# A change to a kernel

A Trainium2 kernel in raw Bass. Each change is traced through the code before it is run; then its result is given, and at the end why.

## The inputs

From the reference program:

~~~python
kernel_name = 'mk_conv_preact_d1_conv_nchw256_ec19a6'
_drawn_inputs = setup_inputs
def setup_inputs(seed: int = 0):
    np.random.seed(seed)
    _w = jnp.asarray
    def _rec_inputs():
        import jax
        import jax.numpy as jnp
        _gk = jax.random.key(seed)
        x = -0.0002422 + 1 * jax.random.normal(jax.random.fold_in(_gk, 1), (16, 256, 80, 80), jnp.float32)
        return x
    x = _rec_inputs()
    def _L0_conv_setup():
        import jax, jax.numpy as jnp
        import numpy as np
        NUM_HEADS = 8
        key = jax.random.key(seed)
        ks = jax.random.split(key, 6)
        B, C, H, W = (16, 256, 80, 80)
        N = H * W
        x = jax.random.normal(ks[0], (B, C, H, W), dtype=jnp.float32)
        qkv_w = jax.random.normal(ks[1], (3 * C, C), dtype=jnp.float32) * C ** (-0.5)
        qkv_b = jax.random.normal(ks[2], (3 * C,), dtype=jnp.float32) * 0.02
        pos_enc = jax.random.normal(ks[3], (1, N, C), dtype=jnp.float32) * 0.02
        proj_w = jax.random.normal(ks[4], (C, C), dtype=jnp.float32) * C ** (-0.5)
        proj_b = jax.random.normal(ks[5], (C,), dtype=jnp.float32) * 0.02
        return {'x': x, 'qkv_w': qkv_w, 'qkv_b': qkv_b, 'pos_enc': pos_enc, 'proj_w': proj_w, 'proj_b': proj_b}
    _L0_conv_all = _L0_conv_setup()
    _L0_conv_in = {k: v for k, v in _L0_conv_all.items() if k in ('qkv_w', 'qkv_b', 'pos_enc', 'proj_w', 'proj_b', )}
    del _L0_conv_all
    return {
        "x": x,
        "L0_conv_qkv_w": _L0_conv_in["qkv_w"],
        "L0_conv_qkv_b": _L0_conv_in["qkv_b"],
        "L0_conv_pos_enc": _L0_conv_in["pos_enc"],
        "L0_conv_proj_w": _L0_conv_in["proj_w"],
        "L0_conv_proj_b": _L0_conv_in["proj_b"],
    }
def setup_inputs(seed=0):
    import zlib
    import numpy as np
    out = dict(_drawn_inputs(seed))
    spreads = {}
    factors = {'L0_conv_pos_enc': 8.0, 'L0_conv_proj_b': 2.705}
    for name, (base, spread) in spreads.items():
        noise = np.random.default_rng([zlib.crc32(name.encode()), seed]).standard_normal(out[name].shape)
        drawn = base * np.exp(spread * noise) if base else spread * noise
        out[name] = jnp.asarray(drawn.astype(out[name].dtype))
    for name, factor in factors.items():
        out[name] = (out[name] * factor).astype(out[name].dtype)
    return out
~~~

## The kernel

This version passes the check below. Parts that the changes do not touch are left out, as marked.

~~~python
from contextlib import ExitStack
import numpy as np
import concourse.bass as bass
from concourse import mybir
B, C, H, W = 16, 256, 80, 80
N = H * W
HEADS = 8
HD = C // HEADS
P = 128
CC = C // P
GROUP = C // 32
BLK = 512
HALF = BLK // 2
TILES = HALF // P
NBLK = 1 + N // BLK
LAST = NBLK - 1
NHB = N // HALF
HPC = P // HD
GRP1 = 16
QSLOTS = 13
WIN = 12
GN_EPS = 1e-5
Z_EPS = 1e-6
def build(nc, x, wqk_d, wv_d, pw_d, bq_d, bk_d, bv_d, pb_d, pos, ident_d, gavg_d, hmask_d, bmask_d, esel_d, posb_d, y):
    F32 = mybir.dt.float32
    F32R = mybir.dt.float32r
    ALU = mybir.AluOpType
    ACT = mybir.ActivationFunctionType
    AX = mybir.AxisListType
    ctx = ExitStack()
    with ctx:
        def sb(name, shape, dt=F32):
            return ctx.enter_context(nc.sbuf_tensor(name, shape, dt))
        def ps(name, shape):
            return ctx.enter_context(nc.psum_tensor(name, shape, F32))
        def sem(name):
            return ctx.enter_context(nc.semaphore(name))
# ... lines 38 to 53 left out
        uhl = sb("uhl", [P, 2, CC, BLK], F32R)
        wqk = sb("wqk", [P, 2, CC, 2 * C], F32R)
        wv = sb("wv", [P, CC, C])
        pw = sb("pw", [P, CC, C])
# ... lines 58 to 61 left out
        mt = sb("mt", [P, CC, C])
        kvm = sb("kvm", [P, CC, P])
        swin = sb("swin", [P, CC, WIN + 32])
        ident = sb("ident", [P, P])
        gavg = sb("gavg", [P, P])
        hmask = sb("hmask", [P, HPC])
        consts = sb("consts", [P, 3])
        ones, zeps, halves3 = consts[:, 0:1], consts[:, 1:2], consts[:, 2:3]
        biases = sb("biases", [P, 3, CC])
        bq, bv, pb = (biases[:, i, :] for i in range(3))
        ksc = sb("ksc", [P, CC])
        stats = sb("stats", [P, CC, NBLK, 6])
        mv = sb("mv", [P, CC, 2])
        landing = sb("landing", [P, 1])
        gmean = sb("gmean", [P, CC])
        gdev = sb("gdev", [P, CC])
        gvar = sb("gvar", [P, CC])
        gtmp = sb("gtmp", [P, CC])
        grs = sb("grs", [P, CC])
        rstd = sb("rstd", [P, CC])
        nbias = sb("nbias", [P, CC])
        banks8 = ps("banks8", [P, 8, BLK])
        psG = banks8[:, 0:2, :]
        psX = banks8[:, 2:5, :]
        psT = banks8[:, 5, :]
        psK = banks8[:, 6:8, :]
        pairs = (psK, banks8[:, 4:6, :])
        zd = nc.dram_tensor("z_rows", (2, P, BLK), F32, kind="Internal").ap()
        zd_tail = nc.dram_tensor("z_tail_rows", (HPC * CC, HALF), F32, kind="Internal").ap()
        g_loaded = sem("g_loaded")
        w_loaded = sem("w_loaded")
        late_loaded = sem("late_loaded")
        x_last = [sem(f"x_last{i}") for i in range(8)]
        y_last = [sem(f"y_last{i}") for i in range(8)]
        z_last = [sem(f"z_last{i}") for i in range(5)]
        x_first = [sem(f"x_first{i}") for i in range(4)]
        xs_landed = [sem(f"xs_landed{i}") for i in range(3)]
        xa_landed = [sem(f"xa_landed{i}") for i in range(3)]
        xr_landed = [sem(f"xr_landed{i}") for i in range(4)]
        y_stored = [sem(f"y_stored{i}") for i in range(4)]
        pos_landed = [sem(f"pos_landed{i}") for i in range(3)]
        pos_stored = [sem(f"pos_stored{i}") for i in range(3)]
        pos_added = sem("pos_added")
        w_high = sem("w_high")
        xh_first = sem("xh_first")
        xn_half = sem("xn_half")
        warm_ready = sem("warm_ready")
        w_low = sem("w_low")
        bvm_ready = sem("bvm_ready")
        bpb_done = sem("bpb_done")
        setup_done = sem("setup_done")
        first_stats = sem("first_stats")
        stats_done = sem("stats_done")
        gn_step = sem("gn_step")
        gn_mean = sem("gn_mean")
        gn_var = sem("gn_var")
        gn_spread = sem("gn_spread")
        gn_sqrt = sem("gn_sqrt")
        gn_newton = sem("gn_newton")
        gn_ready = sem("gn_ready")
        xn_ready = sem("xn_ready")
        xh_ready = sem("xh_ready")
# ... lines 124 to 160 left out
        out_ready = sem("out_ready")
        def by_head(flat):
            return flat.rearrange("p (g h d) -> p g d h", h=HPC, d=HD)
        def by_part(flat):
            return flat.rearrange("p (g d h) -> p g d h", h=HPC, d=HD)
        pos_raw = xr[:, 1:3].rearrange("p s c n -> p (s c) n")
        wqk_raw = xr[:, 0]
# ... lines 168 to 175 left out
        def in_bank(bank):
            return bank.rearrange("p (c n) -> p c n", c=CC)
        def size(t):
            return HALF if t == LAST else BLK
        def tokens(t):
            return bass.ds(t * BLK, size(t))
        def x_part(b, t):
            return x[b, :, :, tokens(t)].rearrange("c p n -> p c n")
        def halves(t):
            return (2 * t,) if t == LAST else (2 * t, 2 * t + 1)
        def tail_or(tail, ring, t, slots):
            return tail if t == LAST else ring[:, t % slots]
        def xs_of(t):
            return tail_or(xs_tail[:], xs, t, 2)
        def xa_of(t):
            return tail_or(xa_tail[:], xa, t, 2)
        def xr_of(t):
            return tail_or(xr_tail[:], xr, t, 3)
# ... lines 194 to 197 left out
        def last_slot(t):
            return 7 if t == LAST else t % 7
        def last_no(t):
            return 16 if t == LAST else 16 * (t // 7 + 1)
        def res_of(n, t):
            return last_of(t) if n == B - 1 else xr_of(t)
        def hl_of(t):
            return tail_or(hl_tail[:], hl, t, 4)
        def q_of(n, t):
            if (n, t) == (B - 1, LAST - 1):
                return posb[:, 0:CC]
            return q_tail[:, n % 2] if t == LAST else q[:, ((NBLK - 1) * n + t) % QSLOTS]
        def q_gone(n, t):
            return (n - 2, LAST) if t == LAST else divmod((NBLK - 1) * n + t - QSLOTS, NBLK - 1)
        def xn_of(n, t):
            return xn[:, (NBLK * n + t) % 2, :, 0:size(t)]
        def par(n, h):
            return (NHB * n + h) % 2
        def zb_of(t):
            return zb[:, t % 2, :, 0:size(t)]
        def half_no(n, h):
            return NHB * n + h + 1
        def blk_no(n, t):
            return NBLK * n + t + 1
        def two_no(n, t, m):
            return CC * (NBLK * n + t) + m + 1
        def landed2(n, t):
            return 16 * (n + 1) if t == LAST else 16 * ((NBLK - 1) // 2 * n + t // 2 + 1)
        def landed3(n, t):
            return 16 * (n + 1) if t == LAST else 16 * ((NBLK - 1) // 3 * n + t // 3 + 1)
        def pos_slot(n, h):
            return (NHB * n + h) % 3
        def pos_no(n, h):
            return 16 * ((NHB * n + h) // 3 + 1)
        def zb_no(n, t):
            return 16 * ((NBLK - 1) // 2 * n + t // 2 + 1)
        def slot2(t):
            return 2 if t == LAST else t % 2
        def slot3(t):
            return 3 if t == LAST else t % 3
        def wait(eng, s, v):
            if v > 0:
                eng.wait_ge(s, v)
        def first(n):
            return n == 0
# ... lines 243 to 256 left out
        def q_at(n, t):
            return (n, t - 2) if t >= 2 else (n - 1, t + NBLK - 2)
        def has_q(n, t):
            return n > 0 or t >= 2
        def stats_at(n, t):
            if first(n):
                plan = ((0, 1), (2, 3), (4, 5), (6,), (7,), (8,), (9,), (10,), (11, 12))
            else:
                plan = ((5,), (), (6,), (), (7,), (8,), (9,), (10, 11), (12,))
            ahead = ((0,), (1, 2), (3,), (4,))
            found = [(n + 1, s) for s in plan[t]] if t < 9 else [(n + 2, s) for s in ahead[t - 9]]
            return [(sn, s) for sn, s in found if sn < B]
        block = ctx.enter_context(nc.Block())
        @block.sync
        def _(sp):
            early = [(wqk_raw, wqk_d.rearrange("c p n -> p c n")), (ident[:], ident_d),
                     (bq[:], bq_d.rearrange("(h d) c -> d h c", h=HPC))]
            late = [(wv[:], wv_d.rearrange("c p n -> p c n")), (pw[:], pw_d.rearrange("c p n -> p c n")), (bmask, bmask_d),
                    (hmask[:], hmask_d.rearrange("(h d) x -> d h x", h=HPC)), (bv[:], bv_d), (pb[:], pb_d)]
            def load_xa(n, t):
                sp.dma_start(xa_of(t), x_part(n, t)).then_inc(xa_landed[slot2(t)], 16)
            def load_xs(n, t):
                sp.dma_start(xs_of(t), x_part(n, t)).then_inc(xs_landed[slot2(t)], 16)
            def load_last(t):
                s = last_slot(t)
                if t in (4, 5, 6):
                    sp.wait_ge(y_stored[t - 4], landed3(B - 2, t + 5))
                elif 7 <= t < LAST:
                    sp.wait_ge(y_last[s], last_no(t) - 16)
                sp.dma_start(last_of(t), x_part(B - 1, t)).then_inc(x_last[s], 16)
            def store_last(t):
# ... lines 288 to 385 left out
            def step(n, t):
                if has_zb(n, t):
                    load_xr(*zb_at(n, t))
                next_pos(n, 2 * t)
                if t != 1 and has_zb(n, t):
                    load_zb(*zb_at(n, t))
                for sn, s in stats_at(n, t):
                    next_xs(sn, s)
                if t == 5 and n + 1 < B:
                    wait(sp, stats_done, NBLK * n)
                    load_xs(n + 1, LAST)
                if n == B - 1 and t == 1:
                    sp.wait_ge(stats_done, NBLK * (B - 1))
                    for i in (0, 1, LAST):
                        load_last(i)
                if t == 1 and not first(n):
                    store_z(n - 1, 0)
                if first(n) and t == 3:
                    load_xa(1, 0)
                    load_xa(1, 1)
                if t == 8 and not first(n):
                    wait(sp, xn_ready, NBLK * n)
                    load_xa(n, LAST)
                if not first(n) and t < LAST:
                    next_xa(n, t + 1)
                elif n + 1 < B and t == LAST:
                    next_xa(n + 1, 0)
                if t < LAST:
                    next_pos(n, 2 * t + 1)
                if has_out(n, t) and (n, t) != (B - 1, LAST):
                    store_y(*out_of(n, t))
                if t == 1 and not first(n):
                    load_zb(n - 1, 0)
                if t == 5 and not first(n):
                    store_z(n - 1, 1)
            def batch(n):
                for t in range(NBLK):
                    step(n, t)
            for t in range(NBLK):
                if t >= 4:
                    sp.wait_ge(x_first[t % 4], 16 * (t // 4))
                sp.dma_start(q_of(0, t), x_part(0, t)).then_inc(x_first[t % 4], 16)
                if t == 3:
                    sp.dma_start(gavg[:], gavg_d).then_inc(g_loaded, 16)
            for dst, src in early:
                sp.dma_start(dst, src).then_inc(w_loaded, 16)
            for i in range(TILES):
                sp.dma_start(bk_b[:, i, :], bk_d.partition_broadcast(P)).then_inc(w_loaded, 16)
            for h in range(4):
                load_raw(h)
            for dst, src in late:
                sp.dma_start(dst, src).then_inc(late_loaded, 16)
            for t in range(2):
                load_xs(1, t)
            for n in range(B):
                if n == 1:
                    sp.wait_ge(setup_done, 1)
                    sp.wait_ge(w_low, 1)
                batch(n)
            load_xr(B - 2, LAST)
# ... lines 446 to 476 left out
        def _(pe):
            mm = nc.tensor.matmul
            def gn_group_mean(n):
                pe.wait_ge(g_loaded, 16)
                if n == 1:
                    pe.wait_ge(setup_done, 1)
                pe.wait_ge(gn_step, 4 * n + 1)
                mm(psX[:, 1, 0:CC], gavg[:], mv[:, :, 0], start=True, stop=True).then_inc(gn_mean, 1)
            def gn_group_var(n):
                pe.wait_ge(gn_spread, n + 1)
                mm(psX[:, 1, 0:CC], gavg[:], gvar[:], start=True, stop=True).then_inc(gn_var, 1)
            def transpose_and_k(n, h):
                t, tok = h // 2, h % 2 * HALF
# ... lines 490 to 500 left out
                if first(n) and h == 0:
                    pe.wait_ge(w_low, 1)
                wait(pe, kr_ready, half_no(n, h) - 2)
                for i in range(TILES):
# ... lines 505 to 594 left out
            def out_step(n, t, u):
                on, ot = out_of(n, t)
                qn, qt = q_at(n, t)
                def bank_free(m):
# ... lines 599 to 602 left out
                    elif ot != LAST:
# ... lines 604 to 606 left out
                        elif ot == 7 and on + 2 < B:
                            pe.wait_ge(gn_step, 4 * (on + 2) + 2)
                        elif ot == 8 and on + 2 < B:
                            pe.wait_ge(gn_step, 4 * (on + 2) + 3)
                output(on, ot, u, psX[:, 0:2], bank_free)
            def step(n, t):
                transpose_and_k(n, 2 * t)
                if t:
                    gram(n, 2 * t - 1)
                elif not first(n):
                    gram(n - 1, NHB - 1)
                if (n, t) == (B - 1, LAST):
                    return
                if has_q(n, t):
                    query_a(n, t)
                if has_out(n, t):
                    out_step(n, t, uhl)
                if t < LAST:
                    transpose_and_k(n, 2 * t + 1)
                    if t == 0 and not first(n):
                        wait(pe, out_ready, two_no(n - 2, LAST - 2, CC - 1))
                        key_sums(n - 1, psX[:, 1])
                    gram(n, 2 * t)
                if has_q(n, t):
                    query_b(n, t)
                if t == 0 and not first(n):
                    kv_product(n - 1, psX[:, 1])
                    pe.wait_ge(q_saved, two_no(*q_at(n, t), 0))
                    denominators(n - 1, 0, psX[:, 2])
                if t == 1 and not first(n):
                    wait(pe, out_ready, two_no(n - 2, LAST - 1, CC - 1))
                    m_product(n - 1, psX[:, 1])
                if t == 2 and not first(n):
                    pe.wait_ge(q_saved, two_no(*q_at(n, t), 0))
                    denominators(n - 1, 1, psX[:, 2])
                if first(n) and t == 6:
                    bias_product()
                if t in (9, 10) and n + 1 < B:
                    if not first(n):
                        on, ot = out_of(n, t)
                        pe.wait_ge(out_ready, two_no(on, ot, CC - 1))
                    if t == 9:
                        gn_group_mean(n + 1)
                    else:
                        gn_group_var(n + 1)
            def batch(n):
                for t in range(NBLK):
                    step(n, t)
# ... lines 655 to 659 left out
            def finish(n):
                q2, q1, q0 = LAST - 2, LAST - 1, LAST
                def free(s, v):
                    return lambda: pe.wait_ge(s, v)
                def out_left(t, u, free0, free1):
                    output(n - 2, t, u, psX[:, 0:2], lambda m: (free0, free1)[m]())
                pe.wait_ge(q_saved, two_no(n - 1, q2 - 1, 0))
                query(n - 1, q2, 0, 2)
                gram(n - 1, NHB - 1)
                pe.wait_ge(q_saved, two_no(n - 1, q2 - 1, 1))
                query(n - 1, q2, 1, 0)
                key_sums(n - 1, psT)
                pe.wait_ge(q_saved, two_no(n - 1, q2, 0))
                query(n - 1, q1, 0, 2)
                pe.wait_ge(kr_ready, NHB * n)
                denominators(n - 1, 0, psK[:, 0, :])
                query_to(n - 1, q1, 1, psK[:, 1, :])
                pe.wait_ge(q_saved, two_no(n - 1, q1, 0))
                for m in range(CC):
                    query_to(n - 1, q0, m, psX[:, 2, m * HALF:(m + 1) * HALF])
                out_left(q2 - 1, uhl, free(q_saved, two_no(n - 1, q2, 1)), free(out_ready, two_no(n - 2, q2 - 2, 1)))
                kv_product(n - 1, psT)
                denominators(n - 1, 1, psK[:, 1, :])
                out_left(q2, hl[:, 0], free(out_ready, two_no(n - 2, q2 - 1, 0)), free(out_ready, two_no(n - 2, q2 - 1, 1)))
                m_product(n - 1, psT)
                out_left(q1, hl[:, 1], free(out_ready, two_no(n - 2, q2, 0)), free(out_ready, two_no(n - 2, q2, 1)))
                out_left(q0, uhl, free(out_ready, two_no(n - 2, q1, 0)), lambda: None)
                for t in range(NBLK):
                    def bank_free(m):
                        if t == 0 and m == 0:
                            pe.wait_ge(gt_ready, n)
                        elif t == 1:
                            pe.wait_ge(out_ready, two_no(n - 2, LAST, 1) if m == 0 else two_no(n - 2, q1, 1))
                        elif t > 1:
                            pe.wait_ge(out_ready, two_no(n - 1, t - 2, m))
                    output(n - 1, t, u_last_of[t % 7], psX[:, 0:2] if t % 2 else psG, bank_free)
            def keep_running(k):
                for _ in range(k):
                    mm(psK[:, 1, 0:C], kvm[:, 0, :], kvm[:].rearrange("p c n -> p (c n)"), start=True, stop=True)
            pe.wait_ge(warm_ready, 1)
            pe.wait_ge(first_stats, NBLK - 3)
            keep_running(5)
            gn_group_mean(0)
            keep_running(2)
            gn_group_var(0)
            keep_running(6)
            pe.wait_ge(w_loaded, 16 * 5)
            for n in range(B):
                batch(n)
            finish(B)
        @block.vector
        def _(dve):
            v = nc.vector
            def gn_channels(n):
                dve.wait_ge(first_stats, NBLK)
                wait(dve, stats_done, NBLK * n)
                v.memset(landing[:], 0.0)
                for c in range(CC):
                    last = v.bn_aggr(mv[:, c, :], stats[:, c, :, :].rearrange("p t s -> p (t s)"))
                last.then_inc(gn_step, 1)
            def gn_offsets(n):
                dve.wait_ge(gn_mean, n + 1)
                dve.wait_ge(gn_step, 4 * n + 1)
                v.tensor_scalar(gmean[:], psX[:, 1, 0:CC], -1.0, None, ALU.mult)
                v.tensor_tensor(gdev[:], mv[:, :, 0], psX[:, 1, 0:CC], ALU.subtract).then_inc(gn_step, 1)
            def gn_variance(n):
                dve.wait_ge(gn_var, n + 1)
                v.tensor_scalar(gvar[:], psX[:, 1, 0:CC], GN_EPS, None, ALU.add)
                v.tensor_scalar(gdev[:], psX[:, 1, 0:CC], GN_EPS, -0.5, ALU.add, ALU.mult).then_inc(gn_step, 1)
            def gn_inverse(n):
                dve.wait_ge(gn_sqrt, n + 1)
                v.reciprocal(grs[:], gtmp[:]).then_inc(gn_step, 1)
            def block_stats(n, t):
                if t == 0:
                    dve.wait_ge(gn_step, 4 * (n - 1) + 1)
                dve.wait_ge(xs_landed[slot2(t)], landed2(n - 1, t))
                for c in range(CC):
                    last = v.bn_stats(stats[:, c, t, :], xs_of(t)[:, c, :])
                last.then_inc(stats_done, 1)
            def x_low_t(n, h):
                hp = par(n, h)
                dve.wait_ge(xth_ready, half_no(n, h))
                v.tensor_tensor(xt[:, hp, 1, :, :].rearrange("p i n -> p (i n)"), psT,
                                xt[:, hp, 0, :, :].rearrange("p i n -> p (i n)"), ALU.subtract).then_inc(xtl_ready, 1)
            def key_add(n, h):
                s = pos_slot(n, h)
                if first(n):
                    dve.wait_ge(pos_added, h + 1)
                else:
                    dve.wait_ge(pos_landed[s], pos_no(n, h) - 16 * len(range(s, NHB, 3)))
                dve.wait_ge(k_done, half_no(n, h))
                v.tensor_tensor(psK[:, par(n, h), :], psK[:, par(n, h), :], posb[:, s, :], ALU.add).then_inc(kt_ready, 1)
            def key_low(n, h):
                hp = par(n, h)
                dve.wait_ge(kh_ready, half_no(n, h))
                v.scalar_tensor_tensor(out=kk[:, hp, :, 1, :], in0=psK[:, hp, :].rearrange("p (i n) -> p i n", i=TILES),
                                       scalar=0.0, in1=kk[:, hp, :, 0, :].bitcast(F32),
                                       op0=ALU.max, op1=ALU.subtract).then_inc(kl_ready, 1)
            def residual(n, t, banks):
                k = size(t)
                if n == B - 1:
                    dve.wait_ge(x_last[last_slot(t)], last_no(t))
                else:
                    dve.wait_ge(xr_landed[slot3(t)], landed3(n, t))
                for m in range(CC):
                    dve.wait_ge(o_done, two_no(n, t, CC - 1 if t == LAST else m))
                    src = banks[:, 0, m * HALF:m * HALF + k] if t == LAST else banks[:, m, 0:k]
                    xs_ = res_of(n, t)[:, m, :]
                    v.scalar_tensor_tensor(out=xs_, in0=src, scalar=pb[:, m:m + 1], in1=xs_,
                                           op0=ALU.add, op1=ALU.add).then_inc(out_ready, 1)
            def g_total(n):
                dve.wait_ge(gl_copied, n + 1)
                v.tensor_tensor(mt[:], psG[:, :, 0:C], mt[:], ALU.add).then_inc(gt_ready, 1)
            def key_scale(n, bank):
                dve.wait_ge(ksum_done, n + 1)
                v.tensor_tensor(swin[:, :, WIN:WIN + CC * HPC].rearrange("p c (h x) -> p c h x", x=CC)[:, :, :, 0], hmask[:].unsqueeze(1).broadcast_to([P, CC, HPC]),
                                bank[:, 0:CC].unsqueeze(2).broadcast_to([P, CC, HPC]),
                                ALU.mult).then_inc(swin_ready, 1)
                v.tensor_copy(ksc[:], bank[:, 0:CC]).then_inc(ksc_ready, 1)
            def kv_masked(n, bank):
                dve.wait_ge(kv_done, n + 1)
                kvt = bank[:, 0:CC * P].rearrange("p (c n) -> p c n", c=CC)
                for h in range(HPC):
                    d = slice(h * HD, (h + 1) * HD)
                    last = v.tensor_copy(kvm[d].rearrange("p c (d h) -> p c d h", h=HPC)[:, :, :, h],
                                         kvt[d].rearrange("p c (d h) -> p c d h", h=HPC)[:, :, :, h])
                last.then_inc(kvm_ready, 1)
            def m_total(n, bank, total):
                dve.wait_ge(m_done, n + 1)
                for c in range(CC):
                    last = v.scalar_tensor_tensor(out=total[:, c, :], in0=bpb[:, c, :], scalar=ksc[:, c:c + 1],
                                                  in1=bank[:, c * C:(c + 1) * C], op0=ALU.mult, op1=ALU.add)
                last.then_inc(m_sum, 1)
            def m_low(n, total):
                dve.wait_ge(mh_ready, n + 1)
                mw = mhl_last if n == B - 1 else mhl
                v.tensor_tensor(mw[:, 1, :, :], total, mw[:, 0, :, :], ALU.subtract).then_inc(ml_ready, 1)
            def invert(n, g, parts=(0, 1)):
                dve.wait_ge(zt_ready, 2 * n + g + 1)
                for i in parts:
                    v.reciprocal(zt[:, g, i * HALF:(i + 1) * HALF], zt[:, g, i * HALF:(i + 1) * HALF]).then_inc(rc_ready, 1)
            def step(n, t):
                junction = not first(n)
                if t == 1 and junction:
                    kv_masked(n - 1, psX[:, 1])
                x_low_t(n, 2 * t)
                key_add(n, 2 * t)
                if t == 1 and junction:
                    invert(n - 1, 0)
                if t == 2 and junction:
                    m_total(n - 1, psX[:, 1], in_bank(psX[:, 1]))
                for sn, s in stats_at(n, t):
                    block_stats(sn, s)
                key_low(n, 2 * t)
                if t == 0 and junction:
                    g_total(n - 1)
                if t == 11 and n + 1 < B:
                    gn_inverse(n + 1)
                if has_out(n, t) and (n, t) != (B - 1, LAST):
                    on, ot = out_of(n, t)
                    residual(on, ot, psX[:, 0:2])
                if t in (3, 4) and junction:
                    invert(n - 1, 1, (t - 3,))
                if t < LAST:
                    x_low_t(n, 2 * t + 1)
                    key_add(n, 2 * t + 1)
                    if t == 0 and junction:
                        key_scale(n - 1, psX[:, 1])
                    if t == 2 and junction:
                        m_low(n - 1, in_bank(psX[:, 1]))
                    key_low(n, 2 * t + 1)
                if n + 1 < B:
                    if t == 8:
                        gn_channels(n + 1)
                    if t == 9:
                        gn_offsets(n + 1)
                    if t == 10:
                        gn_variance(n + 1)
                if first(n):
                    late_setup(t)
            def late_setup(t):
                if t == 2:
                    dve.wait_ge(late_loaded, 16 * 6)
                if t == 5:
                    for c in range(CC):
                        last = v.tensor_scalar(by_part(bvm[:, c, :]), by_head(bmask), bv[:, c:c + 1], None, ALU.mult)
                    last.then_inc(bvm_ready, 1)
                if t == 7:
                    dve.wait_ge(bpb_done, 1)
                    v.tensor_copy(bpb[:].rearrange("p c n -> p (c n)"), psX[:, 1, :]).then_inc(setup_done, 1)
            def batch(n):
                for t in range(NBLK):
                    step(n, t)
            def u_low(n, t):
                dve.wait_ge(uh_ready, blk_no(n, t))
                u = u_last_of[t % 7]
                v.tensor_tensor(u[:, 1, :, 0:size(t)], pairs[t % 2][:, :, 0:size(t)], u[:, 0, :, 0:size(t)],
                                ALU.subtract).then_inc(ul_ready, 1)
            def finish(n):
                key_scale(n - 1, psT)
                g_total(n - 1)
                invert(n - 1, 0)
                residual(n - 2, LAST - 3, psX[:, 0:2])
                kv_masked(n - 1, psT)
                invert(n - 1, 1, (0,))
                residual(n - 2, LAST - 2, psX[:, 0:2])
                m_total(n - 1, psT, mt)
                invert(n - 1, 1, (1,))
                m_low(n - 1, mt[:])
                residual(n - 2, LAST - 1, psX[:, 0:2])
                u_low(n - 1, 0)
                residual(n - 2, LAST, psX[:, 0:2])
                u_low(n - 1, 1)
                for t in range(NBLK):
                    if t + 2 < NBLK:
                        u_low(n - 1, t + 2)
                    residual(n - 1, t, psX[:, 0:2] if t % 2 else psG)
            v.memset(ones, 1.0)
            v.memset(zeps, Z_EPS)
            v.memset(halves3, 1.5)
            v.memset(kvm[:], 0.0).then_inc(warm_ready, 1)
            v.memset(swin[:], 0.0)
            def pos_first(h):
                dve.wait_ge(raw_landed[h], 16)
                v.tensor_tensor(by_part(posb[:, h, :]), by_head(pos_raw[:, h, :]),
                                by_head(bk_b[:].rearrange("p i n -> p (i n)")), ALU.add).then_inc(pos_added, 1)
            def first_x(t):
                dve.wait_ge(x_first[t % 4], 16 * (t // 4 + 1))
                for c in range(CC):
                    last = v.bn_stats(stats[:, c, t, :], q_of(0, t)[:, c, :])
                last.then_inc(first_stats, 1)
            for t in range(NBLK):
                first_x(t)
            gn_channels(0)
            gn_offsets(0)
            gn_variance(0)
            gn_inverse(0)
            pos_first(0)
            for n in range(B):
                batch(n)
            finish(B)
        @block.scalar
        def _(act):
            a = nc.scalar.activation
            def gn_square(n):
                act.wait_ge(gn_step, 4 * n + 2)
                for c in range(CC):
                    last = a(gvar[:, c:c + 1], gdev[:, c:c + 1], ACT.Identity, bias=mv[:, c, 1:2], scale=gdev[:, c:c + 1])
                last.then_inc(gn_spread, 1)
            def gn_root(n):
                act.wait_ge(gn_step, 4 * n + 3)
                a(gtmp[:], gvar[:], ACT.Sqrt).then_inc(gn_sqrt, 1)
            def gn_rstd(n):
                def each(out, src, scale, bias, done):
                    for c in range(CC):
                        k = slice(c, c + 1)
                        if bias is None:
                            last = a(out[:, k], src[:, k], ACT.Identity, scale=scale[:, k])
                        else:
                            last = a(out[:, k], src[:, k], ACT.Identity, bias=bias, scale=scale[:, k])
                    last.then_inc(done, 1)
                act.wait_ge(gn_step, 4 * n + 4)
                each(gtmp, grs, gdev, None, gn_newton)
                act.wait_ge(gn_newton, 3 * n + 1)
                each(gvar, gtmp, grs, halves3, gn_newton)
                act.wait_ge(gn_newton, 3 * n + 2)
                wait(act, xn_ready, NBLK * n)
                each(rstd, gvar, grs, None, gn_newton)
                act.wait_ge(gn_newton, 3 * n + 3)
                each(nbias, gmean, rstd, None, gn_ready)
            def normalise(n, t):
                src = q_of(0, t) if first(n) else xa_of(t)
                if not first(n):
                    act.wait_ge(xa_landed[slot2(t)], landed2(n - 1, t))
                act.wait_ge(gn_ready, n + 1)
                used = NHB * n + (2 * t - 2 if t else -1)
                wait(act, t_done, used)
                wait(act, xl_ready, used)
                for c in range(CC):
                    last = a(xn_of(n, t)[:, c, :], src[:, c, :], ACT.Identity,
                             bias=nbias[:, c:c + 1], scale=rstd[:, c:c + 1])
                last.then_inc(xn_ready, 1)
            def xn_high(n, t):
                if t == LAST:
                    wait(act, q_done, two_no(n - 1, LAST, 1))
                elif t >= 4:
                    act.wait_ge(q_done, two_no(n, t - 4, 1))
                else:
                    wait(act, q_done, two_no(n - 1, t + 8, 1))
                act.wait_ge(xn_ready, blk_no(n, t))
                a(hl_of(t)[:, 0, :, :], xn_of(n, t), ACT.Copy).then_inc(xh_ready, 1)
            def x_high_t(n, h):
                act.wait_ge(t_done, half_no(n, h))
                wait(act, g_done, half_no(n, h) - 2)
                a(xt[:, par(n, h), 0, :, :].rearrange("p i n -> p (i n)"), psT, ACT.Copy).then_inc(xth_ready, 1)
            def key_high(n, h):
                wait(act, g_done, half_no(n, h) - 2)
                act.wait_ge(kt_ready, half_no(n, h))
                a(kk[:, par(n, h), :, 0, :], psK[:, par(n, h), :].rearrange("p (i n) -> p i n", i=TILES),
                  ACT.Relu).then_inc(kh_ready, 1)
            def key_keep(n, h):
                wait(act, ks_done, half_no(n, h) - 2)
                act.wait_ge(kl_ready, half_no(n, h))
                a(kt[:, par(n, h), :], psK[:, par(n, h), :], ACT.Relu).then_inc(kr_ready, 1)
            def save_q(n, t, m, bank):
                save_from(n, t, m, psX[:, bank, 0:size(t)])
# ... lines 966 to 985 left out
                a(mt[:], psG[:, :, C:2 * C], ACT.Copy).then_inc(gl_copied, 1)
            def z_plus(n, g, bank):
                act.wait_ge(den_done, 2 * n + g + 1)
                wait(act, z_stored[g], 16 * n)
                a(zt[:, g, :], bank, ACT.Identity, bias=zeps).then_inc(zt_ready, 1)
            def m_high(n, total):
                act.wait_ge(m_sum, n + 1)
                wait(act, o_done, CC * NBLK * n)
                a(mhl[:, 0, :, :], total, ACT.Copy).then_inc(mh_ready, 1)
            def m_high_last():
                act.wait_ge(m_sum, B)
                act.wait_ge(q_done, two_no(B - 1, LAST, 1))
                a(mhl_last[:, 0, :, :], mt[:], ACT.Copy).then_inc(mh_ready, 1)
            def first_step(t):
                x_high_t(0, 2 * t)
                key_high(0, 2 * t)
                normalise(0, t + 1)
                x_high_t(0, 2 * t + 1)
                key_keep(0, 2 * t)
                xn_high(0, t + 1)
                if has_q(0, t):
                    save_q(*q_at(0, t), 0, 2)
                key_high(0, 2 * t + 1)
                key_keep(0, 2 * t + 1)
                if has_q(0, t):
                    save_q(*q_at(0, t), 1, 0)
                if t == 10:
                    gn_square(1)
                    gn_root(1)
                if t == 11:
                    gn_rstd(1)
            def step(n, t):
                if first(n) and t < LAST:
                    first_step(t)
                    return
                if t in (1, 3) and not first(n):
                    z_plus(n - 1, t // 2, psX[:, 2])
                x_high_t(n, 2 * t)
                if t == 0 and not first(n):
                    g_copy(n - 1)
                if t == LAST and n + 1 < B:
                    normalise(n + 1, 0)
                    xn_high(n + 1, 0)
                key_high(n, 2 * t)
                if has_q(n, t):
                    save_q(*q_at(n, t), 0, 2)
                key_keep(n, 2 * t)
                if (n, t) == (B - 1, LAST):
                    return
                if t < LAST:
                    normalise(n, t + 1)
                    xn_high(n, t + 1)
                if t == 2 and not first(n):
                    m_high(n - 1, in_bank(psX[:, 1]))
                if t < LAST:
                    x_high_t(n, 2 * t + 1)
                if has_u(n, t):
                    u_step(n, t)
                if t == 10 and n + 1 < B:
                    gn_square(n + 1)
                if t == 11 and n + 1 < B:
                    gn_rstd(n + 1)
                if t < LAST:
                    key_high(n, 2 * t + 1)
                    key_keep(n, 2 * t + 1)
                if has_q(n, t):
                    save_q(*q_at(n, t), 1, 0)
                if t == 10 and n + 1 < B:
                    gn_root(n + 1)
            def batch(n):
                for t in range(NBLK):
                    step(n, t)
            def finish(n):
                q2, q1, q0 = LAST - 2, LAST - 1, LAST
                def u_left(t, u, s, v):
                    act.wait_ge(s, v)
                    act.wait_ge(u_ready, blk_no(n - 2, t))
                    a(u[:, 0, :, 0:size(t)], q_of(n - 2, t), ACT.Copy).then_inc(uh_ready, 1)
                def u_last(t):
                    act.wait_ge(u_ready, blk_no(n - 1, t))
                    if t == 0:
                        act.wait_ge(zt_ready, 2 * n)
                    elif t == 1:
                        act.wait_ge(m_sum, n)
                        act.wait_ge(q_saved, two_no(n - 1, q0, 1))
                    else:
                        act.wait_ge(ul_ready, blk_no(n - 1, t - 2))
                    a(pairs[t % 2][:, :, 0:size(t)], q_of(n - 1, t), ACT.Copy)
                    if t == 0:
                        act.wait_ge(q_done, two_no(n - 1, q2, 1))
                    elif t == 1:
                        act.wait_ge(q_done, two_no(n - 1, q1, 1))
                    elif t in (2, 3):
                        act.wait_ge(g_done, NHB * n)
                    elif t < 7:
                        act.wait_ge(o_done, two_no(n - 2, t + 6, 1))
                    else:
                        act.wait_ge(o_done, two_no(n - 1, t - 7, 1))
                    a(u_last_of[t % 7][:, 0, :, 0:size(t)], q_of(n - 1, t), ACT.Copy).then_inc(uh_ready, 1)
                g_copy(n - 1)
                save_q(n - 1, q2, 1, 0)
                save_q(n - 1, q1, 0, 2)
                z_plus(n - 1, 0, psK[:, 0, :])
                save_from(n - 1, q1, 1, psK[:, 1, :])
                act.wait_ge(q_done, two_no(n - 1, q0, 1))
                for m in range(CC):
                    save_from(n - 1, q0, m, psX[:, 2, m * HALF:(m + 1) * HALF])
                u_left(q2, hl[:, 0], q_done, two_no(n - 1, 8, 1))
                u_left(q1, hl[:, 1], q_done, two_no(n - 1, 9, 1))
                z_plus(n - 1, 1, psK[:, 1, :])
                u_left(q0, uhl, o_done, two_no(n - 2, q2 - 1, 1))
                m_high_last()
                for t in range(NBLK):
                    u_last(t)
            gn_square(0)
            act.wait_ge(w_loaded, 16 * 5)
            for c in range(CC):
                last = a(by_part(wqk[:, 0, c, :]), by_head(wqk_raw[:, c, :]), ACT.Copy)
            last.then_inc(w_high, 1)
            gn_root(0)
            gn_rstd(0)
            act.wait_ge(gn_ready, 1)
            for h in halves(0):
                k = slice(h * HALF, (h + 1) * HALF)
                for c in range(CC):
                    last = a(xn_of(0, 0)[:, c, k], q_of(0, 0)[:, c, k], ACT.Identity,
                             bias=nbias[:, c:c + 1], scale=rstd[:, c:c + 1])
                last.then_inc(xn_half if h == 0 else xn_ready, 1)
                act.wait_ge(xn_half if h == 0 else xn_ready, 1)
                high = a(hl_of(0)[:, 0, :, k], xn_of(0, 0)[:, :, k], ACT.Copy)
                high.then_inc(xh_first if h == 0 else xh_ready, 1)
            for n in range(B):
                batch(n)
            finish(B)
        @block.gpsimd
        def _(pool):
            g = nc.gpsimd
            def xn_low(n, t):
                pool.wait_ge(xh_ready, blk_no(n, t))
                for h in halves(t):
                    s = slice(h % 2 * HALF, h % 2 * HALF + HALF)
                    g.tensor_tensor(hl_of(t)[:, 1, :, s], xn_of(n, t)[:, :, s], hl_of(t)[:, 0, :, s],
                                    ALU.subtract).then_inc(xl_ready, 1)
            def key_sum(n, h):
                if h == 0:
                    return
                both = kacc[:].rearrange("p i n -> p (i n)")
                pool.wait_ge(kr_ready, half_no(n, h))
                if h == 1:
                    wait(pool, ksum_done, n)
                    g.tensor_tensor(both, kt[:, 0, :], kt[:, 1, :], ALU.add).then_inc(ks_done, 2)
                else:
                    wait(pool, ks_done, half_no(n, h) - 1)
                    g.tensor_tensor(both, both, kt[:, par(n, h), :], ALU.add).then_inc(ks_done, 1)
                if h == NHB - 1:
                    pool.wait_ge(ks_done, NHB * (n + 1))
                    g.tensor_tensor(kacc[:, 0, :], kacc[:, 0, :], kacc[:, 1, :], ALU.add).then_inc(ks_folded, 1)
            def pos_add(h):
                pool.wait_ge(raw_landed[h % 4], 16 * (h // 4 + 1))
                if h > 2:
                    pool.wait_ge(kt_ready, h - 2)
                    pool.wait_ge(pos_stored[h % 3], pos_no(0, h - 3))
                g.tensor_tensor(by_part(posb[:, pos_slot(0, h), :]), by_head(pos_raw[:, h % 4, :]),
                                by_head(bk_b[:].rearrange("p i n -> p (i n)")), ALU.add).then_inc(pos_added, 1)
            def scale_last(t):
                pool.wait_ge(z_last[t % 5], 16 * (t // 5 + (2 if t == LAST else 1)))
                g.tensor_tensor(q_of(B - 1, t), q_of(B - 1, t), z_places[t % 5][:, :, 0:size(t)], ALU.mult).then_inc(u_ready, 1)
            def scale(n, t):
                if t == LAST:
                    pool.wait_ge(zb_tail_landed, 32 * (n + 1))
                else:
                    pool.wait_ge(zb_landed[t % 2], zb_no(n, t))
                g.tensor_tensor(q_of(n, t), q_of(n, t), zb_of(t), ALU.mult).then_inc(u_ready, 1)
            def u_low(n, t, u):
                pool.wait_ge(uh_ready, blk_no(n, t))
                g.tensor_tensor(u[:, 1, :, 0:size(t)], q_of(n, t), u[:, 0, :, 0:size(t)], ALU.subtract).then_inc(ul_ready, 1)
            def step(n, t):
                if first(n) and t < LAST:
                    pos_add(2 * t + 2)
                    xn_low(0, t + 1)
                    key_sum(0, 2 * t)
                    if t < LAST - 1:
                        pos_add(2 * t + 3)
                    key_sum(0, 2 * t + 1)
                    return
                if has_u(n, t):
                    scale(*u_of(n, t))
                if t == LAST and n + 1 < B:
                    xn_low(n + 1, 0)
                key_sum(n, 2 * t)
                if (n, t) == (B - 1, LAST):
                    return
                if t < LAST:
                    xn_low(n, t + 1)
                if has_u(n, t):
                    u_low(*u_of(n, t), uhl)
                if t < LAST:
                    key_sum(n, 2 * t + 1)
            def batch(n):
                for t in range(NBLK):
                    step(n, t)
            pool.wait_ge(w_high, 1)
            for c in range(CC):
                last = g.tensor_tensor(by_part(wqk[:, 1, c, :]), by_head(wqk_raw[:, c, :]), by_part(wqk[:, 0, c, :]), ALU.subtract)
            last.then_inc(w_low, 1)
            for h in halves(0):
                s = slice(h * HALF, (h + 1) * HALF)
                if h == 0:
                    pool.wait_ge(xh_first, 1)
                else:
                    pool.wait_ge(xh_ready, 1)
                g.tensor_tensor(hl_of(0)[:, 1, :, s], xn_of(0, 0)[:, :, s], hl_of(0)[:, 0, :, s],
                                ALU.subtract).then_inc(xl_ready, 1)
            pool.wait_ge(pos_added, 1)
            pos_add(1)
            for n in range(B):
                batch(n)
            for t in (LAST - 1, LAST):
                scale(B - 2, t)
            for t, u in ((LAST - 2, hl[:, 0]), (LAST - 1, hl[:, 1]), (LAST, uhl)):
# ... lines 1206 to 1208 left out
def kernel(**inputs):
# ... lines 1210 to 1220 left out
    arrays = {
        "x": x.reshape(B, CC, P, N),
        "wqk": np.ascontiguousarray(qkv_w[:2 * C].T).reshape(CC, P, 2 * C),
        "wv": np.ascontiguousarray(qkv_w[2 * C:].T).reshape(CC, P, C),
        "pw": np.ascontiguousarray(proj_w.T).reshape(CC, P, C),
# ... lines 1226 to 1229 left out
        "pos": np.ascontiguousarray(
            np.asarray(inputs["L0_conv_pos_enc"]).reshape(NHB, TILES, P, C).transpose(0, 2, 1, 3)).reshape(NHB, P, TILES * C),
        "ident": np.eye(P, dtype=np.float32),
        "gavg": (chan[:, None] // GROUP == chan[None, :] // GROUP).astype(np.float32) / GROUP,
        "hmask": (chan[:, None] // HD == np.arange(HPC)[None, :]).astype(np.float32),
# ... lines 1235 to 1240 left out
    args = [nc.dram_tensor(name, a.shape, f32, kind="ExternalInput").ap() for name, a in arrays.items()]
    posb = nc.dram_tensor("pos_plus_bk", (NHB, P, TILES * C), f32, kind="Internal").ap()
    y = nc.dram_tensor("y", (B, CC, P, N), f32, kind="ExternalOutput").ap()
# ... lines 1244 to 1247 left out
~~~

## The check

Each version is built for the chip and then run in the instruction-level simulator with its race detector on. The run must end, and the outputs must be finite and agree with the reference within bounds. A version can fail by a data race, a semaphore race, a deadlock, NaN or inf, wrong values, a read of memory that it has not written, or a refusal by the build. The simulator fills memory that was never written with NaN and refuses most reads of bytes that still belong to an earlier tile.

## Change 1, to the kernel above

~~~diff
--- before.py
+++ after.py
@@ -89,7 +89,9 @@
         zd = nc.dram_tensor("z_rows", (2, P, BLK), F32, kind="Internal").ap()
         zd_tail = nc.dram_tensor("z_tail_rows", (HPC * CC, HALF), F32, kind="Internal").ap()
         g_loaded = sem("g_loaded")
+        raw_w_loaded = sem("raw_w_loaded")
         w_loaded = sem("w_loaded")
+        gn_first = sem("gn_first")
         late_loaded = sem("late_loaded")
         x_last = [sem(f"x_last{i}") for i in range(8)]
         y_last = [sem(f"y_last{i}") for i in range(8)]
@@ -269,7 +271,7 @@
         block = ctx.enter_context(nc.Block())
         @block.sync
         def _(sp):
-            early = [(wqk_raw, wqk_d.rearrange("c p n -> p c n")), (ident[:], ident_d),
+            early = [(ident[:], ident_d),
                      (bq[:], bq_d.rearrange("(h d) c -> d h c", h=HPC))]
             late = [(wv[:], wv_d.rearrange("c p n -> p c n")), (pw[:], pw_d.rearrange("c p n -> p c n")), (bmask, bmask_d),
                     (hmask[:], hmask_d.rearrange("(h d) x -> d h x", h=HPC)), (bv[:], bv_d), (pb[:], pb_d)]
@@ -427,6 +429,7 @@
                 sp.dma_start(q_of(0, t), x_part(0, t)).then_inc(x_first[t % 4], 16)
                 if t == 3:
                     sp.dma_start(gavg[:], gavg_d).then_inc(g_loaded, 16)
+            sp.dma_start(wqk_raw, wqk_d.rearrange("c p n -> p c n")).then_inc(raw_w_loaded, 16)
             for dst, src in early:
                 sp.dma_start(dst, src).then_inc(w_loaded, 16)
             for i in range(TILES):
@@ -702,8 +705,8 @@
             gn_group_mean(0)
             keep_running(2)
             gn_group_var(0)
-            keep_running(6)
-            pe.wait_ge(w_loaded, 16 * 5)
+            keep_running(12)
+            pe.wait_ge(w_loaded, 16 * 4)
             for n in range(B):
                 batch(n)
             finish(B)
@@ -722,6 +725,26 @@
                 dve.wait_ge(gn_step, 4 * n + 1)
                 v.tensor_scalar(gmean[:], psX[:, 1, 0:CC], -1.0, None, ALU.mult)
                 v.tensor_tensor(gdev[:], mv[:, :, 0], psX[:, 1, 0:CC], ALU.subtract).then_inc(gn_step, 1)
+            def first_offsets():
+                dve.wait_ge(gn_step, 2)
+                v.tensor_tensor(gtmp[:], gdev[:], gdev[:], ALU.mult).then_inc(gn_first, 1)
+                dve.wait_ge(gn_first, 1)
+                v.tensor_tensor(gvar[:], gtmp[:], mv[:, :, 1], ALU.add).then_inc(gn_spread, 1)
+            def first_rstd():
+                dve.wait_ge(gn_step, 4)
+                v.tensor_tensor(gtmp[:], grs[:], gdev[:], ALU.mult).then_inc(gn_first, 1)
+                dve.wait_ge(gn_first, 2)
+                v.tensor_tensor(gtmp[:], gtmp[:], grs[:], ALU.mult).then_inc(gn_first, 1)
+                dve.wait_ge(gn_first, 3)
+                v.scalar_tensor_tensor(out=rstd[:], in0=gtmp[:], scalar=1.5, in1=grs[:],
+                                       op0=ALU.add, op1=ALU.mult).then_inc(gn_first, 1)
+                dve.wait_ge(gn_first, 4)
+                v.tensor_tensor(nbias[:], gmean[:], rstd[:], ALU.mult).then_inc(gn_ready, 1)
+            def weights_low():
+                dve.wait_ge(w_high, 1)
+                for c in range(CC):
+                    last = v.tensor_tensor(by_part(wqk[:, 1, c, :]), by_head(wqk_raw[:, c, :]), by_part(wqk[:, 0, c, :]), ALU.subtract)
+                last.then_inc(w_low, 1)
             def gn_variance(n):
                 dve.wait_ge(gn_var, n + 1)
                 v.tensor_scalar(gvar[:], psX[:, 1, 0:CC], GN_EPS, None, ALU.add)
@@ -808,9 +831,12 @@
                     invert(n - 1, 0)
                 if t == 2 and junction:
                     m_total(n - 1, psX[:, 1], in_bank(psX[:, 1]))
+                if first(n):
+                    key_low(n, 2 * t)
                 for sn, s in stats_at(n, t):
                     block_stats(sn, s)
-                key_low(n, 2 * t)
+                if not first(n):
+                    key_low(n, 2 * t)
                 if t == 0 and junction:
                     g_total(n - 1)
                 if t == 11 and n + 1 < B:
@@ -877,8 +903,8 @@
             v.memset(ones, 1.0)
             v.memset(zeps, Z_EPS)
             v.memset(halves3, 1.5)
-            v.memset(kvm[:], 0.0).then_inc(warm_ready, 1)
-            v.memset(swin[:], 0.0)
+            v.memset(kvm[:], 0.0)
+            v.memset(swin[:], 0.0).then_inc(warm_ready, 1)
             def pos_first(h):
                 dve.wait_ge(raw_landed[h], 16)
                 v.tensor_tensor(by_part(posb[:, h, :]), by_head(pos_raw[:, h, :]),
@@ -892,8 +918,11 @@
                 first_x(t)
             gn_channels(0)
             gn_offsets(0)
+            first_offsets()
             gn_variance(0)
             gn_inverse(0)
+            first_rstd()
+            weights_low()
             pos_first(0)
             for n in range(B):
                 batch(n)
@@ -920,12 +949,12 @@
                     last.then_inc(done, 1)
                 act.wait_ge(gn_step, 4 * n + 4)
                 each(gtmp, grs, gdev, None, gn_newton)
-                act.wait_ge(gn_newton, 3 * n + 1)
+                act.wait_ge(gn_newton, 3 * (n - 1) + 1)
                 each(gvar, gtmp, grs, halves3, gn_newton)
-                act.wait_ge(gn_newton, 3 * n + 2)
+                act.wait_ge(gn_newton, 3 * (n - 1) + 2)
                 wait(act, xn_ready, NBLK * n)
                 each(rstd, gvar, grs, None, gn_newton)
-                act.wait_ge(gn_newton, 3 * n + 3)
+                act.wait_ge(gn_newton, 3 * (n - 1) + 3)
                 each(nbias, gmean, rstd, None, gn_ready)
             def normalise(n, t):
                 src = q_of(0, t) if first(n) else xa_of(t)
@@ -998,8 +1027,10 @@
                 a(mhl_last[:, 0, :, :], mt[:], ACT.Copy).then_inc(mh_ready, 1)
             def first_step(t):
                 x_high_t(0, 2 * t)
+                normalise(0, t + 1)
                 key_high(0, 2 * t)
-                normalise(0, t + 1)
+                if t == 10:
+                    gn_square(1)
                 x_high_t(0, 2 * t + 1)
                 key_keep(0, 2 * t)
                 xn_high(0, t + 1)
@@ -1010,7 +1041,6 @@
                 if has_q(0, t):
                     save_q(*q_at(0, t), 1, 0)
                 if t == 10:
-                    gn_square(1)
                     gn_root(1)
                 if t == 11:
                     gn_rstd(1)
@@ -1097,13 +1127,13 @@
                 m_high_last()
                 for t in range(NBLK):
                     u_last(t)
-            gn_square(0)
-            act.wait_ge(w_loaded, 16 * 5)
+            act.wait_ge(warm_ready, 1)
+            a(nbias[:, 0:1], ones, ACT.Sqrt)
+            act.wait_ge(raw_w_loaded, 16)
             for c in range(CC):
                 last = a(by_part(wqk[:, 0, c, :]), by_head(wqk_raw[:, c, :]), ACT.Copy)
             last.then_inc(w_high, 1)
             gn_root(0)
-            gn_rstd(0)
             act.wait_ge(gn_ready, 1)
             for h in halves(0):
                 k = slice(h * HALF, (h + 1) * HALF)
@@ -1184,10 +1214,6 @@
             def batch(n):
                 for t in range(NBLK):
                     step(n, t)
-            pool.wait_ge(w_high, 1)
-            for c in range(CC):
-                last = g.tensor_tensor(by_part(wqk[:, 1, c, :]), by_head(wqk_raw[:, c, :]), by_part(wqk[:, 0, c, :]), ALU.subtract)
-            last.then_inc(w_low, 1)
             for h in halves(0):
                 s = slice(h * HALF, (h + 1) * HALF)
                 if h == 0:
~~~

### Trace

1. The hunks in the diff's order.
- New semaphores `raw_w_loaded` and `gn_first`.
- SP: the `wqk_raw` load (xr slot 0) leaves `early` and increments `raw_w_loaded`.
- PE: `keep_running(12)`, then `w_loaded` >= 64 in place of 80.
- DVE: new `first_offsets`, `first_rstd`, `weights_low` (gdev, gtmp, gvar, grs, gmean, rstd, nbias, wqk low half; `gn_spread`, `gn_ready`, `w_low`).
- DVE `step`: in batch 0 `key_low(n, 2 * t)` precedes the block statistics.
- DVE prologue: the `warm_ready` increment moves from the kvm memset to the swin memset; the three new calls are inserted before `pos_first(0)`.
- ACT: `gn_newton` thresholds drop by 3; `normalise` moves before `key_high`, `gn_square(1)` moves up.
- ACT prologue: a Sqrt of `ones` into nbias column 0; `gn_square(0)` and `gn_rstd(0)` go; the w_loaded wait becomes `raw_w_loaded` >= 16.
- Pool: its `w_high` wait and the subtraction into wqk go.

2. Counts. `early` now has ident and bq, plus TILES = 256/128 = 2 loads of bk_b: 4 * 16 = 64, which is PE's wait. `raw_w_loaded` gets exactly 16. Both waits take a full total.

3. `warm_ready`: PE reads kvm in `keep_running`, ACT reads `ones`. The memsets of both precede the swin memset on DVE, whose queue is strict FIFO; the increment on the last covers the earlier ones. The extra matmuls write only psK[:, 1], bank 7, before any K matmul of PE itself.

4. GN arithmetic for image 0. gn_step goes 1 (channels), 2 (offsets), 3 (variance), 4 (inverse). `first_offsets` waits for 2, forms gdev squared, waits gn_first 1, adds mv variance, and raises `gn_spread` to 1; PE `gn_group_var(0)` waits for 1. `gn_variance` makes gdev = -0.5(v + eps). `first_rstd` forms grs*gdev, then times grs, then (that + 1.5)*grs, then nbias = gmean*rstd with gmean = -mean. This equals the removed Newton step. Each dependent read has a gn_first wait of 1, 2, 3, 4 in turn.

5. Does PE overwrite psX[:, 1, 0:2] while DVE reads it? `first_offsets` waits gn_step 2, after both reads, before raising gn_spread. Ordered.

6. Is the warm-up Sqrt into nbias unordered with DVE's nbias write? ACT issues it before `gn_root(0)`; DVE's `gn_inverse(0)` waits `gn_sqrt` 1, and ACT is FIFO, so the DVE write follows. For gtmp, the ACT write waits gn_step 3, after DVE's read of the square; DVE rewrites it after gn_sqrt 1. rstd reaches ACT through gn_ready 1.

7. Semaphores with two producers. gn_spread: DVE raises it to 1, ACT to 2 after gn_step 6. gn_ready: DVE to 1, ACT to 2 in `gn_rstd(1)`, after waiting for 1. No wait can be met by the wrong increment. `gn_newton` starts at zero for n = 1: thresholds 1, 2, 3; for n = 15: 43, 44, 45, matching 3 increments per image from n = 1.

8. Reordering in batch 0. At t = 0, `normalise(0, 1)` has used = 0, so no t_done wait. At t = 5, used = 10: `x_high_t(0, 10)` has already waited for 11; xl_ready 10 comes from Pool's earlier xn_low calls. At t = 10, `gn_square(1)` needs gn_step 6 from DVE's t = 9 tail, and the preceding `key_high(0, 20)` needs kt_ready 21, which DVE produces later than that tail. No cycle. DVE `key_low` waits kh_ready 2t+1, which ACT gives without any statistics of that step. At t = 12, `normalise(1, 0)` needs gn_ready 2, produced in ACT's t = 11. No cycle.

9. `weights_low` on DVE: two fp32 SBUF inputs starting at partition 0, legal; w_high orders both the high half and, through ACT's raw_w_loaded wait, the raw bytes. SP waits w_low before batch 1. The PE wait on w_low remains for h = 0.

10. Removed waits. ACT's `act.wait_ge(w_loaded, 16 * 5)` covered ident, bq and both bk_b loads as well as the raw weights. Who leaned on it? bk_b is written by `sp.dma_start(bk_b[:, i, :], ...).then_inc(w_loaded, 16)`. It is read by DVE in `pos_first(0)`, whose only own wait is `dve.wait_ge(raw_landed[h], 16)`. Before, DVE had waited gn_sqrt 1, ACT reached `gn_root(0)` only after w_loaded 80, so bk_b was ordered before the read.

11. Does another path remain? DVE's waits before `pos_first(0)` are x_first, first_stats, gn_step, gn_mean, gn_var, gn_sqrt, gn_first, w_high. PE increments gn_mean and gn_var before its w_loaded wait. ACT now has only warm_ready, raw_w_loaded and gn_step behind gn_sqrt and w_high. raw_w_loaded belongs to a DMA issued before the bk_b loads. None carries w_loaded.

12. Could raw_landed[0] carry it? Its DMA is issued on SP after the two bk_b DMAs. The Trainium skill's DMA page says completion is not FIFO per issuing engine and that placing two DMAs on one queue does not replace a completion wait. It also says the increment is a strongly ordered write behind earlier writes of the same SDMA engine, so with k = 16 on both the bytes may well land on the chip; as semaphore edges, though, the load's own w_loaded is never waited for. `load_raw` is left out, so a w_loaded wait inside it cannot be excluded.

13. Pool's `pos_add(1)` also reads bk_b. It used to be covered by Pool's w_high wait; now it has xh_first, xh_ready, pos_added and raw_landed, all derived from the same ACT and DVE chains. The same gap exists there. The bq reader follows q_done behind PE's w_loaded 64, and ident is PE's own, so those close.

14. Weighing. Arithmetic, counts and queue order hold. The bk_b load against the DVE read in `pos_first(0)` has no printed ordering left, and it is met before the first key add. Forecast: the race detector reports this SBUF access pair; the doubt is the unseen `load_raw` and whether queue order of the two loads is credited.

Verdict before the run: it fails with a data race (chance of passing: 30 in 100).

### Result

The version passed the check. It also gave the right result on a Trainium2 chip.

## Why change 1 passed

A near version failed with a data race:

~~~text
RaceCondition: Single-core race (core 0)
WRITE(gtmp) without proper synchronization with prior op WRITE(gtmp) which is Activation instruction #1, but this WRITE is only synchronized with Activation instructions through #0.
Prior Instruction I-27639 : ACT Activation wait:S[warm_ready]>=1 out=[dt.float32@gtmp_set:[[2, 128], [1, 1]]] in=[dt.float32@consts_set:[[3, 128], [1, 1]], 0, 1, 0] func=ActivationFunctionType.Sqrt 
Current Instruction I-22582 : DVE TensorTensor wait:S[gn_step]>=2 out=[dt.float32@gtmp_set:[[2, 128], [1, 2]]] in=[dt.float32@gdev_set:[[2, 128], [1, 2]], dt.float32@gdev_set:[[2, 128], [1, 2]]] op=AluOpType.mult  update:S[gn_first]++1
~~~

From that version to this one:

~~~diff
--- before.py
+++ after.py
@@ -1129,5 +1129,5 @@
                     u_last(t)
             act.wait_ge(warm_ready, 1)
-            a(gtmp[:, 0:1], ones, ACT.Sqrt)
+            a(nbias[:, 0:1], ones, ACT.Sqrt)
             act.wait_ge(raw_w_loaded, 16)
             for c in range(CC):
~~~

The easiest place to break is the new warm-up Sqrt on ACT, which writes a tile that DVE also writes. The near version used `a(gtmp[:, 0:1], ones, ACT.Sqrt)`. `first_offsets` then wrote `gtmp` behind only `gn_step` >= 2, which DVE itself increments. The message names that pair: ACT Activation I-27639 and DVE TensorTensor I-22582, the latter ordered only through Activation #0. With `gn_square(0)` removed from ACT, nothing before that write makes DVE wait for ACT.

This version writes `nbias[:, 0:1]`. DVE first writes `nbias` at the end of `first_rstd`, after `gn_inverse(0)` waited for `gn_sqrt` >= 1. ACT increments `gn_sqrt` in `gn_root(0)`, issued behind the warm-up; the Trainium skill's PSUM page calls the ScalarE queue strict FIFO.

The `bk_b` reads lost their `w_loaded` wait, yet passed. The likely cover is `raw_landed`: `load_raw` is called on SP after both `bk_b` loads. The Trainium skill's DMA page says a semaphore increment lands only after every earlier write from that SDMA engine, and that 128-partition tiles use all 16. If the raw load spreads the same way, its full 16 also covers `bk_b`. No message shows how the checker credits this.

The trace in hindsight. Steps 12 to 14 went wrong. Step 12 stated the strongly ordered increment, allowed that "the bytes may well land on the chip", then set it aside because "the load's own w_loaded is never waited for". It was assumed, unchecked, that only a load's own semaphore can order it. The printed calls pointed the other way, though the body of `load_raw` is left out: `bk_b` is loaded with `partition_broadcast(P)`, the `pos` rows have P = 128 partitions, the `bk_b` loads are issued first on the same queue, and both `pos_first(0)` and `pos_add(1)` wait for the later load. The page's warning against relying on order concerns a later DMA on fewer engines, or one DMA reading another's output; this is a compute read after a full later increment. Step 11's list is true of the waits before `pos_first(0)`; the likely cover is that function's own wait on `raw_landed`, which step 12 set aside. Step 13 repeats the error for Pool and also wrongly derives `raw_landed` from the ACT and DVE chains, although the wait is for an SP load.

Step 6 closed the actual risk of the near version correctly. Step 9 calls both inputs fp32, but `wqk` is declared `F32R`; nothing turns on it.

To carry over. When a scratch write is added on one engine and a wait-carrying step is moved off it, check the next writer of that tile for a wait on that engine. When a DMA wait is removed, test whether a later load on the same queue, spread over the same engines, is awaited in full before calling it a race.
